# Graph layer: neighbor max aggregation, linear, ReLU, residual, layer norm

A Trainium2 kernel in raw Bass, and a series of changes to it. Each change is traced through the code, then its result is given.

Each tile of 128 nodes passes through a software pipeline of steps on five engines: ACT turns adjacency into signs and masks, PE transposes them and finds the first neighbor per chunk, and Vector finds the few remaining neighbors, which Pool gathers from `x_rows`. So that PE can fetch rows by matmul, every 128-row chunk of `x` is split into three bf16 parts in `x_parts`: ACT's `high_of` and `mid_of` write parts 0 and 1, `rest_of` and `low_of` make the remainder and part 2, and the splits run `AHEAD` = 13 chunks in front of the steps. `(t >> 4)` stands for `t // CHUNKS`, so a batch has 16 chunks and `x_parts` holds two batches. The first 12 steps and the last ones are unrolled with integer counts, those between run in a `Fori` with register counts, and counting semaphores order all engines. If any node has more extra neighbors than `SLOTS`, `crowded` sends all tiles through a slower general path.

## The inputs

The reference program's inputs, by name, type and shape:

~~~text
x: float32 [8, 2048, 256]
adj: int32 [8, 2048, 2048]
L0_gnn_W: float32 [512, 256]
L0_gnn_b: float32 [256]
~~~

## The kernel

This version passes the check below.

~~~python
from contextlib import ExitStack
import concourse.bass as bass
from concourse import mybir
P = 128
ALU = mybir.AluOpType
ACT = mybir.ActivationFunctionType
AX_X = mybir.AxisListType.X
BF16 = mybir.dt.bfloat16
F16 = mybir.dt.float16
F32 = mybir.dt.float32
I32 = mybir.dt.int32
U32 = mybir.dt.uint32
S = 25
SLOTS = 6
WORD = 16
QUARTERS = 4
PARTS = 3
UNROLL = 4
RANKS = 32
RING = 5
EPS = 1e-5
LOWEST = -3.4028234663852886e38
TRANSPOSE, PREFIX, FETCH, EXTRAS, MERGE, PROJECT, LINEAR, NORM, SCALE, STORE = 1, 2, 3, 4, 6, 7, 8, 8, 9, 10
AHEAD = 13
LEAD = 3
WARM = 12
def graph_layer(nc, x, adj, w, b, out):
    B, N, C = x.shape
    TILES = B * N // P
    CHUNKS = N // P
    CPQ = CHUNKS // QUARTERS
    PAIRS = CHUNKS // 2
    GROUPS = N // WORD
    GPC = P // WORD
    K = 2 * C // P
    x_rows = x.rearrange("b n c -> (b n) c")
    x_tiles = x.rearrange("b (t p) c -> (b t) p c", p=P)
    adj_tiles = adj.rearrange("b (t p) m -> (b t) p m", p=P)
    out_tiles = out.rearrange("b (t p) c -> (b t) p c", p=P)
    with ExitStack() as ctx:
        def sb(name, shape, dt=F32):
            return ctx.enter_context(nc.sbuf_tensor(name, shape, dt))
        def ps(name, shape, dt=F32):
            return ctx.enter_context(nc.psum_tensor(name, shape, dt))
        def sem(name):
            return ctx.enter_context(nc.semaphore(name))
        adj_t = sb("adj_t", [P, 4, N], I32)
        sign_t = sb("sign_t", [P, 2, N], BF16)
        mask_T = sb("mask_T", [P, 4, CHUNKS, P], BF16)
        first_T = sb("first_T", [P, 4, CHUNKS, P], BF16)
        g_key = sb("g_key", [P, N], F16)
        top_words = sb("top_words", [P, 2, 8], I32)
        group_id = sb("group_id", [P, 2, 8], I32)
        bits = sb("bits", [P, 2, 8, WORD], I32)
        column = sb("column", [P, 2, 8, WORD])
        found = sb("found", [P, 2, 8, WORD])
        extras = sb("extras", [P, 4, 8])
        valid = sb("valid", [P, 4, 8])
        offset = sb("offset", [P, 2, 8])
        index = sb("index", [P, 4, 8], U32)
        gathered = sb("gathered", [P, 2, SLOTS, C])
        pair_max = sb("pair_max", [P, 2, 2, C])
        half_max = sb("half_max", [P, 2, C])
        chunk_max = sb("chunk_max", [P, 4, C])
        merged = sb("merged", [P, 2, C])
        agg = sb("agg", [P, 2, C])
        x_t = sb("x_t", [P, 4, C])
        h_T = sb("h_T", [P, 2, K, P])
        y_t = sb("y_t", [P, 4, C])
        stats = sb("stats", [P, 2, 6])
        mean_var = sb("mean_var", [P, 4, 2])
        std = sb("std", [P, 4])
        rstd = sb("rstd", [P, 4])
        shift = sb("shift", [P, 4])
        out_t = sb("out_t", [P, 2, C])
        x_parts = sb("x_parts", [P, 2 * CHUNKS, PARTS, C], BF16)
        x_ahead = sb("x_ahead", [P, 4, C])
        x_rest = sb("x_rest", [P, 2, C])
        iota_i = sb("iota_i", [P, P], I32)
        ident_f = sb("ident_f", [P, P])
        ident_b = sb("ident_b", [P, P], BF16)
        first_w = sb("first_w", [P, P], BF16)
        word_i = sb("word_i", [P, GPC], I32)
        word_a = sb("word_a", [P, GPC])
        word_b = sb("word_b", [P, GPC])
        word_w = sb("word_w", [P, GPC], BF16)
        word_less = sb("word_less", [P, GPC], BF16)
        bit_of = sb("bit_of", [P, WORD], I32)
        place = sb("place", [P, WORD])
        group_row = sb("group_row", [1, GROUPS], BF16)
        ones_b = sb("ones_b", [1, P], BF16)
        ones_b3 = sb("ones_b3", [PARTS, P], BF16)
        b_split = sb("b_split", [1, PARTS, C], BF16)
        b_rest = sb("b_rest", [1, C])
        b_parts = sb("b_parts", [PARTS, C], BF16)
        ones_col = sb("ones_col", [P, 1])
        w_t = sb("w_t", [P, K, C])
        b_row = sb("b_row", [1, C])
        eps_t = sb("eps_t", [P, 1])
        own_i = sb("own_i", [P, UNROLL], I32)
        local_i = sb("local_i", [P, UNROLL], I32)
        own_f = sb("own_f", [P, UNROLL])
        local_f = sb("local_f", [P, UNROLL])
        crowded = sb("crowded", [P, 1])
        crowded_i = sb("crowded_i", [1, 1], I32)
        descending = sb("descending", [P, N], F16)
        ranks = sb("ranks", [P, RANKS], F16)
        g_valid = sb("g_valid", [P, S])
        g_offset = sb("g_offset", [P, 2, S])
        g_index = sb("g_index", [P, S], U32)
        floor = sb("floor", [P, 1])
        from_end = sb("from_end", [P, 1])
        mask_ps = ps("mask_ps", [P, 8, P], BF16)
        prefix_ps = ps("prefix_ps", [P, CPQ, P])
        fetch_ps = ps("fetch_ps", [P, 4, 2, C])
        words_ps = ps("words_ps", [P, 512])
        h_ps = ps("h_ps", [P, K, P])
        consts_landed = sem("consts_landed")
        bias_spread = sem("bias_spread")
        pool_consts = sem("pool_consts")
        dve_consts = sem("dve_consts")
        sp_gate = sem("sp_gate")
        pool_gate = sem("pool_gate")
        dve_gate = sem("dve_gate")
        act_gate = sem("act_gate")
        pe_gate = sem("pe_gate")
        adj_landed = [sem(f"adj_landed_{r}") for r in range(4)]
        ahead_landed = [sem(f"ahead_landed_{r}") for r in range(4)]
        x_landed = [sem(f"x_landed_{r}") for r in range(4)]
        rows_landed = [sem(f"rows_landed_{r}") for r in range(2)]
        out_stored = [sem(f"out_stored_{r}") for r in range(2)]
        signed = sem("signed")
        mask_full = sem("mask_full")
        mask_ready = sem("mask_ready")
        prefix_full = sem("prefix_full")
        first_ready = sem("first_ready")
        fetch_full = sem("fetch_full")
        fetch_read = sem("fetch_read")
        words_full = sem("words_full")
        words_read = sem("words_read")
        index_ready = sem("index_ready")
        agg_ready = sem("agg_ready")
        h_full = sem("h_full")
        h_ready = sem("h_ready")
        linear_full = sem("linear_full")
        y_ready = sem("y_ready")
        var_ready = sem("var_ready")
        std_ready = sem("std_ready")
        scale_ready = sem("scale_ready")
        out_ready = sem("out_ready")
        split_done = sem("split_done")
        high_ready = sem("high_ready")
        rest_ready = sem("rest_ready")
        mid_ready = sem("mid_ready")
        dve_chain = sem("dve_chain")
        flag_summed = sem("flag_summed")
        flag_ready = sem("flag_ready")
        g_desc = sem("g_desc")
        g_adj_landed = sem("g_adj_landed")
        g_x_landed = sem("g_x_landed")
        g_adj_used = sem("g_adj_used")
        g_index_ready = sem("g_index_ready")
        g_row_landed = [sem(f"g_row_landed_{r}") for r in range(RING)]
        g_rows_free = sem("g_rows_free")
        g_agg_ready = sem("g_agg_ready")
        g_transposed = sem("g_transposed")
        g_h_ready = sem("g_h_ready")
        g_linear_ready = sem("g_linear_ready")
        g_relu_ready = sem("g_relu_ready")
        g_var_ready = sem("g_var_ready")
        g_std_ready = sem("g_std_ready")
        g_scale_ready = sem("g_scale_ready")
        g_out_ready = sem("g_out_ready")
        g_out_stored = sem("g_out_stored")
        block = ctx.enter_context(nc.Block())
        def wait(eng, s, value, gate=None):
            if isinstance(value, int):
                if value > 0:
                    eng.wait_ge(s, value)
            else:
                eng.wait_ge(s, value)
                if gate is not None:
                    eng.sem_inc(gate, 1)
        def run_steps(eng, step):
            for s in range(WARM):
                step(s, s % UNROLL)
            with eng.Fori(WARM // UNROLL, TILES // UNROLL) as g:
                for u in range(UNROLL):
                    step(g * UNROLL + u, u)
            for s in range(TILES, TILES + STORE + 1):
                step(s, s % UNROLL)
        def alive(t):
            return not isinstance(t, int) or 0 <= t < TILES
        def turn(t, u, lag, ring):
            r = (u - lag) % ring
            return r, ((t - r) // ring + 1) if isinstance(t, int) else None
        def landed(eng, sems, t, u, lag, per=16, gate=None):
            ring = len(sems)
            r = (u - lag) % ring
            if isinstance(t, int):
                eng.wait_ge(sems[r], per * (t // ring + 1))
            else:
                wait(eng, sems[r], (t - r) * (per // ring) + per, gate)
        def dram(ap, t):
            if isinstance(t, int):
                return ap[t]
            return ap[bass.ds(t, 1), :, :].rearrange("a p m -> (a p) m")
        def part_of(a, k):
            if isinstance(a, int):
                return x_parts[:, a % (2 * CHUNKS), k, :]
            return x_parts[:, bass.ds(a & (2 * CHUNKS - 1), 1), k, :].rearrange("p a f -> p (a f)")
        def load_ahead(sp, a, r):
            t = a % TILES if isinstance(a, int) else a & (TILES - 1)
            wait(sp, rest_ready, a - 3, sp_gate)
            sp.dma_start(x_ahead[:, r, :], dram(x_tiles, t)).then_inc(ahead_landed[r], 16)
        @block.sync
        def _(sp):
            def load_adj(t, r):
                wait(sp, signed, QUARTERS * (t - 3), sp_gate)
                sp.dma_start(adj_t[:, r, :], dram(adj_tiles, t)).then_inc(adj_landed[r], 16)
            for a in range(4):
                load_ahead(sp, a, a)
            load_adj(0, 0)
            sp.dma_start(w_t[:], w.rearrange("(k p) n -> p k n", p=P)).then_inc(consts_landed, 16)
            sp.dma_start(b_row[:], b.rearrange("(a n) -> a n", a=1)).then_inc(consts_landed, 16)
            for t in range(1, LEAD):
                load_adj(t, t)
            sp.wait_ge(dve_consts, 1)
            sp.dma_start(b_parts[:], b_split[:]).then_inc(bias_spread, 16)
            for a in range(4, AHEAD + 1):
                load_ahead(sp, a, a % 4)
            def step(s, u):
                t = s + LEAD
                if alive(t):
                    load_adj(t, (u + LEAD) % 4)
                a = s + AHEAD + 1
                if not isinstance(s, int) or s < TILES:
                    load_ahead(sp, a, (u + AHEAD + 1) % 4)
                t = s - (PROJECT - 2)
                if alive(t):
                    wait(sp, y_ready, t - 3, sp_gate)
                    r = (u - (PROJECT - 2)) % 4
                    sp.dma_start(x_t[:, r, :], dram(x_tiles, t)).then_inc(x_landed[r], 16)
                t = s - STORE
                if alive(t):
                    wait(sp, out_ready, t + 1, sp_gate)
                    r = (u - STORE) % 2
                    sp.dma_start(dram(out_tiles, t), out_t[:, r, :]).then_inc(out_stored[r], 16)
            for s in range(WARM):
                step(s, s % UNROLL)
            with sp.Fori(WARM // UNROLL, TILES // UNROLL - 1) as g:
                for u in range(UNROLL):
                    step(g * UNROLL + u, u)
            for s in range(TILES - UNROLL, TILES + STORE + 1):
                step(s, s % UNROLL)
            for r in range(2):
                sp.wait_ge(out_stored[r], 16 * TILES // 2)
            sp.wait_ge(flag_ready, 1)
            flag = sp.value_load(crowded_i[0:1, 0:1], min_val=0, max_val=1)
            with sp.If(flag > 0):
                with sp.Fori(0, TILES) as t:
                    wait(sp, g_adj_used, t + 1, sp_gate)
                    sp.dma_start(adj_t[:, 0, :], dram(adj_tiles, t)).then_inc(g_adj_landed, 16)
                    wait(sp, g_scale_ready, t + 1, sp_gate)
                    sp.dma_start(x_t[:, 0, :], dram(x_tiles, t)).then_inc(g_x_landed, 16)
                    wait(sp, g_out_ready, t + 1, sp_gate)
                    sp.dma_start(dram(out_tiles, t), out_t[:, 0, :]).then_inc(g_out_stored, 16)
                    wait(sp, g_out_stored, 16 * (t + 1), sp_gate)
        @block.gpsimd
        def _(pool):
            chain = [0]
            def done(ins):
                chain[0] += 1
                ins.then_inc(pool_gate, 1)
                pool.wait_ge(pool_gate, chain[0])
            G = nc.gpsimd
            G.memset(ident_f[:], 0.0).then_inc(pool_gate, 1)
            G.memset(word_a[:], 0.0).then_inc(pool_gate, 1)
            G.memset(ones_b3[:], 1.0)
            G.memset(ones_b[:], 1.0)
            G.memset(ones_col[:], 1.0)
            G.memset(crowded[:], 0.0)
            G.memset(eps_t[:], EPS)
            chain[0] = 2
            pool.wait_ge(pool_gate, 2)
            done(G.affine_select(out=ident_f[:], in_=ident_f[:], compare_op=ALU.not_equal, fill=1.0, base=0,
                                 pattern=[[-1, P]], channel_multiplier=1))
            done(G.iota(iota_i[:], [[1, P]], base=0, channel_multiplier=-1))
            done(G.iota(word_i[:], [[-WORD, GPC]], base=0, channel_multiplier=1))
            done(G.iota(bits[:, 0, 0, :], [[1, WORD]], base=0, channel_multiplier=0))
            done(G.iota(bits[:, 1, :, :], [[1, GROUPS]], base=0, channel_multiplier=0))
            done(G.iota(own_i[:], [[P, UNROLL]], base=-2 * UNROLL * P, channel_multiplier=1))
            G.drain().then_inc(pool_consts, 1)
            def rest_of(a, r):
                wait(pool, split_done, a - 1, pool_gate)
                wait(pool, high_ready, a + 1, pool_gate)
                G.tensor_tensor(x_rest[:, r % 2, :], x_ahead[:, r, :], part_of(a, 0), ALU.subtract).then_inc(rest_ready, 1)
            def low_of(a, r):
                wait(pool, mid_ready, a + 1, pool_gate)
                G.tensor_tensor(part_of(a, 2), x_rest[:, r % 2, :], part_of(a, 1), ALU.subtract).then_inc(split_done, 1)
            rest_of(0, 0)
            for a in range(AHEAD):
                if a + 1 < AHEAD:
                    rest_of(a + 1, (a + 1) % 4)
                low_of(a, a % 4)
            def step(s, u):
                if not isinstance(s, int) or s < TILES:
                    rest_of(s + AHEAD, (u + AHEAD) % 4)
                t = s - EXTRAS
                if alive(t):
                    wait(pool, index_ready, t + 1, pool_gate)
                    wait(pool, agg_ready, t - 1, pool_gate)
                    r = (u - EXTRAS) % 2
                    for j in range(SLOTS):
                        if j == SLOTS // 2 and (not isinstance(s, int) or s < TILES):
                            low_of(s + AHEAD, (u + AHEAD) % 4)
                        G.indirect_dma_start(
                            out=gathered[:, r, j, :], out_offset=None, in_=x_rows[:, :],
                            in_offset=bass.IndirectOffsetOnAxis(ap=index[:, (u - EXTRAS) % 4, j:j + 1], axis=0),
                        ).then_inc(rows_landed[r], 16)
                elif not isinstance(s, int) or s < TILES:
                    low_of(s + AHEAD, (u + AHEAD) % 4)
            run_steps(pool, step)
            pool.wait_ge(flag_ready, 1)
            flag = pool.value_load(crowded_i[0:1, 0:1], min_val=0, max_val=1)
            with pool.If(flag > 0):
                G.iota(adj_t[:, 1, :], [[-1, N]], base=N, channel_multiplier=0).then_inc(g_desc, 1)
                G.iota(own_i[:, 0:1], [[0, 1]], base=-P, channel_multiplier=1).then_inc(g_desc, 1)
                with pool.Fori(0, TILES) as t:
                    wait(pool, g_index_ready, t + 1, pool_gate)
                    for j in range(S):
                        wait(pool, g_rows_free, t * S + (j + 1), pool_gate)
                        G.indirect_dma_start(
                            out=gathered[:, 0, j % RING, :], out_offset=None, in_=x_rows[:, :],
                            in_offset=bass.IndirectOffsetOnAxis(ap=g_index[:, j:j + 1], axis=0),
                        ).then_inc(g_row_landed[j % RING], 16)
        @block.vector
        def _(dve):
            V = nc.vector
            linear = h_ps.ap().rearrange("p k n -> p (k n)")[:, 0:C]
            count = [0]
            def done(ins):
                count[0] += 1
                ins.then_inc(dve_chain, 1)
                return count[0]
            def need(n):
                dve.wait_ge(dve_chain, n)
            dve.wait_ge(pool_consts, 1)
            done(V.tensor_copy(ident_b[:], ident_f[:]))
            need(done(V.tensor_scalar(found[:, 0].rearrange("p a b -> p (a b)"), iota_i[:], 0.0, -2.0, ALU.is_gt, ALU.mult)))
            done(V.tensor_tensor(first_w[:], found[:, 0].rearrange("p a b -> p (a b)"), ident_f[:], ALU.add))
            need(done(V.tensor_scalar(bits[:, 0, 1, :], bits[:, 0, 0, :], 0, None, ALU.bitwise_and)))
            need(done(V.tensor_scalar(bits[:, 0, 1, :], bits[:, 0, 1, :], GROUPS, None, ALU.bitwise_or)))
            need(done(V.tensor_tensor(bit_of[:], bits[:, 0, 1, :], bits[:, 0, 0, :], ALU.logical_shift_left)))
            done(V.tensor_scalar(place[:], bits[:, 0, 0, :], 1.0, None, ALU.add))
            need(done(V.tensor_copy(group_row[0:1, :], bits[0:1, 1].rearrange("p a b -> p (a b)"))))
            need(done(V.tensor_copy(word_b[:], word_i[:])))
            for j in range(WORD):
                need(done(V.tensor_scalar(column[:, 0, 0, 0:GPC], word_b[:], float(j), float(GROUPS << j), ALU.is_equal, ALU.mult)))
                need(done(V.tensor_tensor(word_a[:], word_a[:], column[:, 0, 0, 0:GPC], ALU.add)))
            need(done(V.tensor_copy(word_w[:], word_a[:])))
            need(done(V.tensor_scalar(word_less[:], word_a[:], -1.0, None, ALU.mult)))
            dve.wait_ge(consts_landed, 32)
            need(done(V.tensor_copy(b_split[:, 0, :], b_row[:])))
            need(done(V.tensor_tensor(b_rest[:], b_row[:], b_split[:, 0, :], ALU.subtract)))
            need(done(V.tensor_copy(b_split[:, 1, :], b_rest[:])))
            need(done(V.tensor_tensor(b_split[:, 2, :], b_rest[:], b_split[:, 1, :], ALU.subtract)))
            dve.sem_inc(dve_consts, 1)
            def restart():
                need(count[0])
                dve.sem_clear(dve_chain)
                count[0] = 0
            restart()
            def step(s, u):
                if u == 0:
                    need(done(V.tensor_scalar(own_i[:], own_i[:], UNROLL * P, None, ALU.add)))
                    done(V.tensor_copy(own_f[:], own_i[:]))
                    need(done(V.tensor_scalar(local_i[:], own_i[:], N - 1, None, ALU.bitwise_and)))
                    need(done(V.tensor_scalar(local_f[:], local_i[:], 1.0, None, ALU.add)))
                fetch, words, merge, norm, scale = s - FETCH, s - EXTRAS, s - MERGE, s - NORM, s - SCALE
                f4, e4, e2, m4, m2 = (u - FETCH) % 4, (u - EXTRAS) % 4, (u - EXTRAS) % 2, (u - MERGE) % 4, (u - MERGE) % 2
                n4, n2, s4 = (u - NORM) % 4, (u - NORM) % 2, (u - SCALE) % 4
                f2 = (u - FETCH) % 2
                step_of = {}
                def chunk_pair(i):
                    if alive(fetch):
                        wait(dve, fetch_full, PAIRS * fetch + (i + 1))
                        to, new = pair_max[:, i % 2], fetch_ps[:, i % 4]
                        if i == 0:
                            ins = V.tensor_scalar(to, new, 0.0, None, ALU.max)
                        else:
                            wait(dve, fetch_read, PAIRS * fetch + i)
                            ins = V.tensor_tensor(to, new, pair_max[:, (i - 1) % 2], ALU.max)
                        ins.then_inc(fetch_read, 1)
                def merge_slot(j):
                    if alive(merge) and j < SLOTS:
                        if j == 0:
                            landed(dve, rows_landed, merge, u, MERGE, per=16 * SLOTS)
                        else:
                            need(step_of["merge", j - 1])
                        have = chunk_max[:, m4, :] if j == 0 else merged[:, (j - 1) % 2, :]
                        to = agg[:, m2, :] if j == SLOTS - 1 else merged[:, j % 2, :]
                        ins = V.scalar_tensor_tensor(to, gathered[:, m2, j, :], valid[:, m4, j:j + 1], have, ALU.mult, ALU.max)
                        if j == SLOTS - 1:
                            ins.then_inc(agg_ready, 1)
                        else:
                            step_of["merge", j] = done(ins)
                chunk_pair(0)
                if alive(words):
                    wait(dve, words_full, words + 1, dve_gate)
                    V.max(top_words[:, e2, :], words_ps[:, 0:GROUPS]).then_inc(words_read, 1)
                merge_slot(0)
                chunk_pair(1)
                if alive(words):
                    wait(dve, words_read, words + 1)
                    a = done(V.tensor_scalar(group_id[:, e2, :], top_words[:, e2, :], GROUPS - 1, None, ALU.bitwise_and))
                    done(V.tensor_tensor(bits[:, e2], top_words[:, e2, :].unsqueeze(2).to_broadcast([P, 8, WORD]),
                                         bit_of[:].unsqueeze(1).to_broadcast([P, 8, WORD]), ALU.bitwise_and))
                merge_slot(1)
                if alive(words):
                    need(a)
                    c = done(V.scalar_tensor_tensor(column[:, e2], group_id[:, e2, :].unsqueeze(2).to_broadcast([P, 8, WORD]),
                                                    float(WORD), place[:].unsqueeze(1).to_broadcast([P, 8, WORD]),
                                                    ALU.mult, ALU.add))
                chunk_pair(2)
                merge_slot(2)
                if alive(words):
                    need(c)
                    f = done(V.scalar_tensor_tensor(found[:, e2], bits[:, e2], 0.0, column[:, e2], ALU.is_gt, ALU.mult))
                chunk_pair(3)
                if alive(words):
                    need(f)
                    e = done(V.max(extras[:, e4, :], found[:, e2].rearrange("p a b -> p (a b)")))
                if alive(norm):
                    wait(dve, linear_full, norm + 1)
                    V.scalar_tensor_tensor(y_t[:, n4, :], linear, 0.0, x_t[:, n4, :], ALU.max, ALU.add).then_inc(y_ready, 1)
                chunk_pair(4)
                if alive(words):
                    need(e)
                    v = done(V.tensor_scalar(valid[:, e4, :], extras[:, e4, :], 0.0, None, ALU.is_gt))
                    done(V.tensor_tensor(crowded[:], crowded[:], extras[:, e4, SLOTS:SLOTS + 1], ALU.max))
                merge_slot(3)
                if alive(words):
                    need(v)
                    o = done(V.scalar_tensor_tensor(offset[:, e2, :], extras[:, e4, :], local_f[:, u:u + 1],
                                                    valid[:, e4, :], ALU.subtract, ALU.mult))
                chunk_pair(5)
                if alive(words):
                    need(o)
                    V.tensor_scalar(index[:, e4, :], offset[:, e2, :], own_f[:, u:u + 1], None, ALU.add).then_inc(index_ready, 1)
                merge_slot(4)
                if alive(norm):
                    wait(dve, y_ready, norm + 1)
                    n = done(V.bn_stats(stats[:, n2, :], y_t[:, n4, :]))
                chunk_pair(6)
                merge_slot(5)
                if alive(norm):
                    need(n)
                    V.bn_aggr(mean_var[:, n4, :], stats[:, n2, :]).then_inc(var_ready, 1)
                if alive(scale):
                    wait(dve, std_ready, scale + 1)
                    r = done(V.reciprocal(rstd[:, s4:s4 + 1], std[:, s4:s4 + 1]))
                chunk_pair(7)
                if alive(scale):
                    need(r)
                    V.scalar_tensor_tensor(shift[:, s4:s4 + 1], mean_var[:, s4, 0:1], -1.0, rstd[:, s4:s4 + 1],
                                           ALU.mult, ALU.mult).then_inc(scale_ready, 1)
                if alive(fetch):
                    last = pair_max[:, (PAIRS - 1) % 2]
                    wait(dve, fetch_read, PAIRS * (fetch + 1))
                    done(V.tensor_tensor(chunk_max[:, f4, :], last[:, 0, :], last[:, 1, :], ALU.max))
                if u == UNROLL - 1:
                    restart()
            run_steps(dve, step)
            restart()
            dve.sem_inc(flag_summed, 1)
            dve.wait_ge(flag_summed, 2)
            V.tensor_scalar(crowded_i[:], words_ps[0:1, 0:1], 0.0, None, ALU.is_gt).then_inc(flag_ready, 1)
            dve.wait_ge(flag_ready, 1)
            flag = dve.value_load(crowded_i[0:1, 0:1], min_val=0, max_val=1)
            with dve.If(flag > 0):
                key = g_key[:]
                own, local = own_i[:, 0:1], local_i[:, 0:1]
                dve.wait_ge(g_desc, 2)
                need(done(V.tensor_copy(descending[:], adj_t[:, 1, :])))
                dve.sem_inc(g_adj_used, 1)
                dve.sem_inc(g_scale_ready, 1)
                dve.sem_inc(g_rows_free, RING)
                with dve.Fori(0, TILES) as t:
                    dve.sem_clear(dve_chain)
                    count[0] = 0
                    need(done(V.tensor_scalar(own, own, P, None, ALU.add)))
                    need(done(V.tensor_copy(own_f[:, 0:1], own)))
                    need(done(V.tensor_scalar(local, own, N - 1, None, ALU.bitwise_and)))
                    need(done(V.tensor_scalar(from_end[:], local, -1.0, float(N), ALU.mult, ALU.add)))
                    wait(dve, g_adj_landed, 16 * (t + 1))
                    need(done(V.scalar_tensor_tensor(key, adj_t[:, 0, :], 0.0, descending[:], ALU.not_equal, ALU.mult)))
                    dve.sem_inc(g_adj_used, 1)
                    for r in range(0, RANKS, 8):
                        need(done(V.max(ranks[:, r:r + 8], key)))
                        if r + 8 < RANKS:
                            need(done(V.match_replace(key, ranks[:, r:r + 8], key, 0.0)))
                    need(done(V.tensor_scalar(g_valid[:], ranks[:, 0:S], 0.0, None, ALU.is_gt)))
                    need(done(V.tensor_scalar(g_offset[:, 0], ranks[:, 0:S], -1.0, from_end[:, 0:1], ALU.mult, ALU.add)))
                    need(done(V.tensor_tensor(g_offset[:, 1], g_offset[:, 0], g_valid[:], ALU.mult)))
                    need(done(V.tensor_scalar(g_index[:], g_offset[:, 1], own_f[:, 0:1], None, ALU.add)))
                    dve.sem_inc(g_index_ready, 1)
                    need(done(V.tensor_scalar(floor[:], ranks[:, S:S + 1], 0.0, LOWEST, ALU.is_gt, ALU.mult)))
                    for j in range(S):
                        wait(dve, g_row_landed[j % RING], t * (16 * S // RING) + 16 * (j // RING + 1))
                        if j == 0:
                            need(done(V.tensor_scalar(agg[:, 0, :], gathered[:, 0, 0, :], g_valid[:, 0:1], floor[:, 0:1],
                                                      ALU.mult, ALU.max)))
                        else:
                            need(done(V.scalar_tensor_tensor(agg[:, 0, :], gathered[:, 0, j % RING, :], g_valid[:, j:j + 1],
                                                             agg[:, 0, :], ALU.mult, ALU.max)))
                        dve.sem_inc(g_rows_free, 1)
                    dve.sem_inc(g_agg_ready, 1)
                    wait(dve, g_relu_ready, t + 1)
                    need(done(V.tensor_tensor(y_t[:, 0, :], half_max[:, 0, :], x_t[:, 0, :], ALU.add)))
                    need(done(V.bn_stats(stats[:, 0, :], y_t[:, 0, :])))
                    need(done(V.bn_aggr(mean_var[:, 0, :], stats[:, 0, :])))
                    dve.sem_inc(g_var_ready, 1)
                    wait(dve, g_std_ready, t + 1)
                    need(done(V.reciprocal(rstd[:, 0:1], std[:, 0:1])))
                    need(done(V.scalar_tensor_tensor(shift[:, 0:1], mean_var[:, 0, 0:1], -1.0, rstd[:, 0:1], ALU.mult, ALU.mult)))
                    dve.sem_inc(g_scale_ready, 1)
        @block.tensor
        def _(pe):
            T = nc.tensor
            pe.wait_ge(pool_consts, 1)
            pe.wait_ge(dve_consts, 1)
            pe.wait_ge(consts_landed, 32)
            pe.wait_ge(bias_spread, 16)
            linear = h_ps.ap().rearrange("p k n -> p (k n)")[:, 0:C]
            def step(s, u):
                t = s - FETCH
                if isinstance(t, int):
                    step_in(s, u, t // CHUNKS % 2)
                else:
                    with pe.If((t & CHUNKS) == 0):
                        step_in(s, u, 0)
                    with pe.Else():
                        step_in(s, u, 1)
            def step_in(s, u, half):
                t = s - EXTRAS
                if alive(t):
                    r4 = (u - EXTRAS) % 4
                    wait(pe, words_read, t)
                    for c in range(CHUNKS):
                        word = words_ps[:, c * GPC:(c + 1) * GPC]
                        T.matmul(word, mask_T[:, r4, c, :], word_w[:], start=(c == 0), stop=False, skip_group_check=True)
                        T.matmul(word, first_T[:, r4, c, :], word_less[:], start=False, stop=False, skip_group_check=True)
                    T.matmul(words_ps[:, 0:GROUPS], ones_b[0:1, :], group_row[0:1, :], start=False, stop=True,
                             skip_group_check=True).then_inc(words_full, 1)
                for q in range(QUARTERS):
                    t = s - FETCH
                    if alive(t):
                        if q == 0:
                            wait(pe, split_done, (t // CHUNKS + 1 if isinstance(t, int) else (t >> 4) + 1) * CHUNKS, pe_gate)
                        wait(pe, first_ready, QUARTERS * t + (q + 1), pe_gate)
                        for i in range(2 * q, 2 * q + 2):
                            wait(pe, fetch_read, PAIRS * t + (i - 3))
                            for c in range(2 * i, 2 * i + 2):
                                for k in range(PARTS):
                                    last = T.matmul(fetch_ps[:, i % 4, c % 2, :], first_T[:, (u - FETCH) % 4, c, :],
                                                    x_parts[:, half * CHUNKS + c, k, :], start=(k == 0), stop=(k == PARTS - 1))
                            last.then_inc(fetch_full, 1)
                    t = s - TRANSPOSE
                    if alive(t):
                        wait(pe, signed, QUARTERS * t + (q + 1), pe_gate)
                        wait(pe, mask_ready, QUARTERS * t + q)
                        for c in range(q * CPQ, (q + 1) * CPQ):
                            last = T.transpose(mask_ps[:, c - q * CPQ, :], sign_t[:, (u - TRANSPOSE) % 2, c * P:(c + 1) * P], ident_b[:])
                        last.then_inc(mask_full, 1)
                    t = s - PREFIX
                    if alive(t):
                        wait(pe, first_ready, QUARTERS * t + q, pe_gate)
                        wait(pe, mask_ready, QUARTERS * t + (q + 1))
                        T.matmul(prefix_ps[:], first_w[:], mask_T[:, (u - PREFIX) % 4, q * CPQ:(q + 1) * CPQ, :],
                                 start=True, stop=True).then_inc(prefix_full, 1)
                    t = s - PROJECT
                    if alive(t) and q == 2:
                        r4, r2 = (u - PROJECT) % 4, (u - PROJECT) % 2
                        landed(pe, x_landed, t, u, PROJECT, gate=pe_gate)
                        wait(pe, y_ready, t, pe_gate)
                        wait(pe, agg_ready, t + 1, pe_gate)
                        for k in range(K):
                            src = x_t[:, r4, :] if k < K // 2 else agg[:, r2, :]
                            c = (k % (K // 2)) * P
                            last = T.transpose(h_ps[:, k, :], src[:, c:c + P], ident_f[:])
                        last.then_inc(h_full, 1)
                    t = s - LINEAR
                    if alive(t) and q == 0:
                        wait(pe, h_ready, t + 1, pe_gate)
                        for k in range(K):
                            T.matmul(linear, h_T[:, (u - LINEAR) % 2, k, :], w_t[:, k, :], start=(k == 0), stop=False)
                        T.matmul(linear, ones_b3[:], b_parts[:], start=False, stop=True).then_inc(linear_full, 1)
            run_steps(pe, step)
            pe.wait_ge(flag_summed, 1)
            T.matmul(words_ps[0:1, 0:1], crowded[:, 0:1], ones_col[:, 0:1], start=True, stop=True).then_inc(flag_summed, 1)
            pe.wait_ge(flag_ready, 1)
            flag = pe.value_load(crowded_i[0:1, 0:1], min_val=0, max_val=1)
            with pe.If(flag > 0):
                with pe.Fori(0, TILES) as t:
                    wait(pe, g_x_landed, 16 * (t + 1), pe_gate)
                    wait(pe, g_agg_ready, t + 1, pe_gate)
                    for k in range(K):
                        src = x_t[:, 0, :] if k < K // 2 else agg[:, 0, :]
                        c = (k % (K // 2)) * P
                        last = T.transpose(h_ps[:, k, :], src[:, c:c + P], ident_f[:])
                    last.then_inc(g_transposed, 1)
                    wait(pe, g_h_ready, t + 1, pe_gate)
                    for k in range(K):
                        T.matmul(linear, h_T[:, 0, k, :], w_t[:, k, :], start=(k == 0), stop=False)
                    T.matmul(linear, ones_b3[:], b_parts[:], start=False, stop=True).then_inc(g_linear_ready, 1)
        @block.scalar
        def _(act):
            A = nc.scalar
            act.wait_ge(pool_consts, 1)
            linear = h_ps.ap().rearrange("p k n -> p (k n)")[:, 0:C]
            def high_of(a, r):
                landed(act, ahead_landed, a, r, 0, gate=act_gate)
                if not isinstance(a, int) or a >= 2 * CHUNKS:
                    wait(act, fetch_full, PAIRS * (a - CHUNKS), act_gate)
                A.copy(part_of(a, 0), x_ahead[:, r, :]).then_inc(high_ready, 1)
            def mid_of(a, r):
                wait(act, rest_ready, a + 1, act_gate)
                A.copy(part_of(a, 1), x_rest[:, r % 2, :]).then_inc(mid_ready, 1)
            high_of(0, 0)
            for a in range(AHEAD):
                if a + 1 < AHEAD:
                    high_of(a + 1, (a + 1) % 4)
                mid_of(a, a % 4)
            def step(s, u):
                for q in range(QUARTERS):
                    t = s
                    if alive(t):
                        if q == 0:
                            wait(act, mask_full, QUARTERS * (t - 1), act_gate)
                            landed(act, adj_landed, t, u, 0)
                        part = slice(q * (N // QUARTERS), (q + 1) * (N // QUARTERS))
                        A.activation(sign_t[:, u % 2, part], adj_t[:, u % 4, part], ACT.Sign).then_inc(signed, 1)
                    if not isinstance(s, int) or s < TILES:
                        if q == 0:
                            high_of(s + AHEAD, (u + AHEAD) % 4)
                        if q == 2:
                            mid_of(s + AHEAD, (u + AHEAD) % 4)
                    t = s - TRANSPOSE
                    if alive(t):
                        if q == 0:
                            wait(act, words_full, t - 3, act_gate)
                        wait(act, mask_full, QUARTERS * t + (q + 1))
                        A.activation(mask_T[:, (u - TRANSPOSE) % 4, q * CPQ:(q + 1) * CPQ, :], mask_ps[:, 0:CPQ, :],
                                     ACT.Abs).then_inc(mask_ready, 1)
                    t = s - PREFIX
                    if alive(t):
                        wait(act, prefix_full, QUARTERS * t + (q + 1))
                        A.activation(first_T[:, (u - PREFIX) % 4, q * CPQ:(q + 1) * CPQ, :], prefix_ps[:],
                                     ACT.Relu).then_inc(first_ready, 1)
                    t = s - PROJECT
                    if alive(t) and q == 3:
                        wait(act, h_full, t + 1)
                        A.copy(h_T[:, (u - PROJECT) % 2], h_ps[:]).then_inc(h_ready, 1)
                t = s - NORM
                if alive(t):
                    r4 = (u - NORM) % 4
                    wait(act, var_ready, t + 1)
                    A.activation(std[:, r4:r4 + 1], mean_var[:, r4, 1:2], ACT.Sqrt, bias=eps_t[:, 0:1]).then_inc(std_ready, 1)
                t = s - SCALE
                if alive(t):
                    r4, r2 = (u - SCALE) % 4, (u - SCALE) % 2
                    if not isinstance(t, int):
                        wait(act, out_stored[r2], (t - r2) * 8)
                    elif t >= 2:
                        act.wait_ge(out_stored[r2], 16 * (t // 2))
                    wait(act, scale_ready, t + 1)
                    A.activation(out_t[:, r2, :], y_t[:, r4, :], ACT.Identity, bias=shift[:, r4:r4 + 1],
                                 scale=rstd[:, r4:r4 + 1]).then_inc(out_ready, 1)
            run_steps(act, step)
            act.wait_ge(flag_ready, 1)
            flag = act.value_load(crowded_i[0:1, 0:1], min_val=0, max_val=1)
            with act.If(flag > 0):
                for r in range(2):
                    act.wait_ge(out_stored[r], 16 * TILES // 2)
                with act.Fori(0, TILES) as t:
                    wait(act, g_transposed, t + 1)
                    A.copy(h_T[:, 0], h_ps[:]).then_inc(g_h_ready, 1)
                    wait(act, g_linear_ready, t + 1)
                    A.activation(half_max[:, 0, :], linear, ACT.Relu).then_inc(g_relu_ready, 1)
                    wait(act, g_var_ready, t + 1)
                    A.activation(std[:, 0:1], mean_var[:, 0, 1:2], ACT.Sqrt, bias=eps_t[:, 0:1]).then_inc(g_std_ready, 1)
                    wait(act, g_scale_ready, t + 2)
                    A.activation(out_t[:, 0, :], y_t[:, 0, :], ACT.Identity, bias=shift[:, 0:1],
                                 scale=rstd[:, 0:1]).then_inc(g_out_ready, 1)
_INS = ["x", "adj", "L0_gnn_W", "L0_gnn_b"]
def kernel(**inputs):
    import numpy as _np
    import concourse.bacc as _bacc
    from concourse import mybir as _mybir
    from concourse.bass_utils import run_bass_kernel_spmd as _run
    nc = _bacc.Bacc("TRN2", target_bir_lowering=False, num_devices=1)
    arrays, args = {}, []
    for name in _INS:
        a = _np.ascontiguousarray(inputs[name])
        arrays[f"in_{name}"] = a
        args.append(nc.dram_tensor(f"in_{name}", a.shape, _mybir.dt.from_np(a.dtype), kind="ExternalInput").ap())
    shape = inputs["x"].shape
    args.append(nc.dram_tensor("out_0", shape, _mybir.dt.float32, kind="ExternalOutput").ap())
    graph_layer(nc, *args)
    r = _run(nc, [arrays], core_ids=[0])
    return r.results[0]["out_0"]
~~~

## The check

Each version is built for the chip and then run in the instruction-level simulator with its race detector on. The run must end, and the outputs must be finite and agree with the reference within bounds. A version can fail by a data race (a PSUM bank conflict among them), a semaphore race, a deadlock, NaN or inf, wrong values, a read of memory that it has not written, or a refusal by the build. The simulator fills memory that was never written with NaN and refuses most reads of bytes that still belong to an earlier tile.

## Change 1, to the kernel above

~~~diff
--- before.py
+++ after.py
@@ -11,7 +11,7 @@
 I32 = mybir.dt.int32
 U32 = mybir.dt.uint32
 S = 25
-SLOTS = 6
+SLOTS = 5
 WORD = 16
 QUARTERS = 4
 PARTS = 3
@@ -209,6 +209,15 @@
             if isinstance(a, int):
                 return x_parts[:, a % (2 * CHUNKS), k, :]
             return x_parts[:, bass.ds(a & (2 * CHUNKS - 1), 1), k, :].rearrange("p a f -> p (a f)")
+        def rest_of(eng, a, r):
+            gate = pool_gate if eng is nc.gpsimd else None
+            wait(eng, split_done, a - 1, gate)
+            wait(eng, high_ready, a + 1, gate)
+            eng.tensor_tensor(x_rest[:, r % 2, :], x_ahead[:, r, :], part_of(a, 0), ALU.subtract).then_inc(rest_ready, 1)
+        def low_of(eng, a, r):
+            gate = pool_gate if eng is nc.gpsimd else None
+            wait(eng, mid_ready, a + 1, gate)
+            eng.tensor_tensor(part_of(a, 2), x_rest[:, r % 2, :], part_of(a, 1), ALU.subtract).then_inc(split_done, 1)
         def load_ahead(sp, a, r):
             t = a % TILES if isinstance(a, int) else a & (TILES - 1)
             wait(sp, rest_ready, a - 3, sp_gate)
@@ -291,35 +300,20 @@
             done(G.iota(bits[:, 1, :, :], [[1, GROUPS]], base=0, channel_multiplier=0))
             done(G.iota(own_i[:], [[P, UNROLL]], base=-2 * UNROLL * P, channel_multiplier=1))
             G.drain().then_inc(pool_consts, 1)
-            def rest_of(a, r):
-                wait(pool, split_done, a - 1, pool_gate)
-                wait(pool, high_ready, a + 1, pool_gate)
-                G.tensor_tensor(x_rest[:, r % 2, :], x_ahead[:, r, :], part_of(a, 0), ALU.subtract).then_inc(rest_ready, 1)
-            def low_of(a, r):
-                wait(pool, mid_ready, a + 1, pool_gate)
-                G.tensor_tensor(part_of(a, 2), x_rest[:, r % 2, :], part_of(a, 1), ALU.subtract).then_inc(split_done, 1)
-            rest_of(0, 0)
-            for a in range(AHEAD):
-                if a + 1 < AHEAD:
-                    rest_of(a + 1, (a + 1) % 4)
-                low_of(a, a % 4)
             def step(s, u):
                 if not isinstance(s, int) or s < TILES:
-                    rest_of(s + AHEAD, (u + AHEAD) % 4)
+                    rest_of(nc.gpsimd, s + AHEAD, (u + AHEAD) % 4)
+                    low_of(nc.gpsimd, s + AHEAD, (u + AHEAD) % 4)
                 t = s - EXTRAS
                 if alive(t):
                     wait(pool, index_ready, t + 1, pool_gate)
                     wait(pool, agg_ready, t - 1, pool_gate)
                     r = (u - EXTRAS) % 2
                     for j in range(SLOTS):
-                        if j == SLOTS // 2 and (not isinstance(s, int) or s < TILES):
-                            low_of(s + AHEAD, (u + AHEAD) % 4)
                         G.indirect_dma_start(
                             out=gathered[:, r, j, :], out_offset=None, in_=x_rows[:, :],
                             in_offset=bass.IndirectOffsetOnAxis(ap=index[:, (u - EXTRAS) % 4, j:j + 1], axis=0),
                         ).then_inc(rows_landed[r], 16)
-                elif not isinstance(s, int) or s < TILES:
-                    low_of(s + AHEAD, (u + AHEAD) % 4)
             run_steps(pool, step)
             pool.wait_ge(flag_ready, 1)
             flag = pool.value_load(crowded_i[0:1, 0:1], min_val=0, max_val=1)
@@ -371,6 +365,11 @@
                 dve.sem_clear(dve_chain)
                 count[0] = 0
             restart()
+            rest_of(nc.vector, 0, 0)
+            for a in range(AHEAD):
+                if a + 1 < AHEAD:
+                    rest_of(nc.vector, a + 1, (a + 1) % 4)
+                low_of(nc.vector, a, a % 4)
             def step(s, u):
                 if u == 0:
                     need(done(V.tensor_scalar(own_i[:], own_i[:], UNROLL * P, None, ALU.add)))
@@ -556,8 +555,10 @@
                 for q in range(QUARTERS):
                     t = s - FETCH
                     if alive(t):
-                        if q == 0:
-                            wait(pe, split_done, (t // CHUNKS + 1 if isinstance(t, int) else (t >> 4) + 1) * CHUNKS, pe_gate)
+                        if isinstance(t, int):
+                            wait(pe, split_done, t // CHUNKS * CHUNKS + (q + 1) * CPQ)
+                        elif q == 0:
+                            wait(pe, split_done, ((t >> 4) + 1) * CHUNKS, pe_gate)
                         wait(pe, first_ready, QUARTERS * t + (q + 1), pe_gate)
                         for i in range(2 * q, 2 * q + 2):
                             wait(pe, fetch_read, PAIRS * t + (i - 3))
@@ -644,7 +645,7 @@
                     if not isinstance(s, int) or s < TILES:
                         if q == 0:
                             high_of(s + AHEAD, (u + AHEAD) % 4)
-                        if q == 2:
+                        if q == 1:
                             mid_of(s + AHEAD, (u + AHEAD) % 4)
                     t = s - TRANSPOSE
                     if alive(t):
~~~

The change lowers `SLOTS` to 5, moves the first `AHEAD` splits from Pool to Vector, issues `low_of` ahead of the gathers, moves `mid_of` to `q == 1`, and gives PE's static steps per-quarter `split_done` targets. Two things are to be checked: whether Pool's first `rest_of` and `low_of` are ordered after Vector's last `low_of`, and whether each `split_done` count implies that the `x_rest` and `x_parts` data it guards are finished.

Pool's first step issues `rest_of(nc.gpsimd, s + AHEAD, (u + AHEAD) % 4)` and then `low_of` for chunk 13. The first waits for `split_done` of `a - 1` = 12, which is Vector's `low_of` through chunk 11. The second waits only for `mid_ready` of 14. ACT makes its middle parts in order, so that count says chunk 12's middle part exists; it does not say that Vector's `low_of` for chunk 12 has run. No Pool wait up to there names that instruction, so Vector's increment for chunk 12 and Pool's for chunk 13 are unordered.

In step 1, `rest_of` for chunk 14 waits for `split_done` of 13. Thirteen Vector increments meet it, and so do twelve from Vector plus Pool's own. In the second case chunk 14 writes `x_rest[:, r % 2, :]` in slot 0 while Vector may still be reading chunk 12 from slot 0. The count no longer names the finished chunks. The wait at 13 is a semaphore race.

Verdict: it fails with a semaphore race.

Result: the version failed with a semaphore race.

~~~text
SemaphoreRace: Pool (I-457) waits for semaphore $144 split_done >= 13, which can be met by DVE (I-1295) (incremented it to 13) and also by Pool (I-455) (incremented it to 14): on hardware the wait may pass after either.
~~~

## Change 2, to the kernel above

~~~diff
--- before.py
+++ after.py
@@ -556,8 +556,10 @@
                 for q in range(QUARTERS):
                     t = s - FETCH
                     if alive(t):
-                        if q == 0:
-                            wait(pe, split_done, (t // CHUNKS + 1 if isinstance(t, int) else (t >> 4) + 1) * CHUNKS, pe_gate)
+                        if isinstance(t, int):
+                            wait(pe, split_done, t // CHUNKS * CHUNKS + (q + 1) * CPQ)
+                        elif q == 0:
+                            wait(pe, split_done, ((t >> 4) + 1) * CHUNKS, pe_gate)
                         wait(pe, first_ready, QUARTERS * t + (q + 1), pe_gate)
                         for i in range(2 * q, 2 * q + 2):
                             wait(pe, fetch_read, PAIRS * t + (i - 3))
~~~

In PE's static steps the change replaces the single wait on `split_done` for a whole batch of `CHUNKS` with one wait per quarter, and leaves the loop's wait as it was. Two things are to be checked: whether each quarter's target covers every `x_parts` chunk which that quarter's matmuls read, and whether increments of `split_done` arrive in chunk order, so that a count identifies the chunks finished.

Quarter `q` runs `for i in range(2 * q, 2 * q + 2)` with two chunks per pair, so it reads chunks 4q to 4q + 3 of the tile's batch. The static target is `t // CHUNKS * CHUNKS + (q + 1) * CPQ`: for tiles 0 to 8 that is 4, 8, 12 and 16, exactly one more than the last chunk read. After the loop the targets stay at or below `TILES`, while Pool makes `TILES` + 13 splits. The loop still asks for the whole batch at `q == 0`.

Only Pool's `low_of` increments `split_done`, and it is issued in chunk order. The Trainium skill's GPSIMD page states that each core starts an instruction after its share of the previous one, and that completion needs all eight cores; so chunk a + 1 cannot complete before chunk a. `low_of` waits for `mid_ready` of a + 1, `mid_of` for `rest_ready`, and `rest_of` for `high_ready`, so the count covers parts 0 and 1 too. Chunk 15 belongs to step 2 on Pool and ACT, before PE's first fetch in step 3, so no wait circles back.

Verdict: it passes the check.

Result: the version passed the check.

## Change 3, to the kernel above

This one passes the check and is taken as given; some later changes start from it.

~~~diff
--- before.py
+++ after.py
@@ -209,6 +209,15 @@
             if isinstance(a, int):
                 return x_parts[:, a % (2 * CHUNKS), k, :]
             return x_parts[:, bass.ds(a & (2 * CHUNKS - 1), 1), k, :].rearrange("p a f -> p (a f)")
+        def rest_of(eng, a, r):
+            gate = pool_gate if eng is nc.gpsimd else None
+            wait(eng, split_done, a - 1, gate)
+            wait(eng, high_ready, a + 1, gate)
+            eng.tensor_tensor(x_rest[:, r % 2, :], x_ahead[:, r, :], part_of(a, 0), ALU.subtract).then_inc(rest_ready, 1)
+        def low_of(eng, a, r):
+            gate = pool_gate if eng is nc.gpsimd else None
+            wait(eng, mid_ready, a + 1, gate)
+            eng.tensor_tensor(part_of(a, 2), x_rest[:, r % 2, :], part_of(a, 1), ALU.subtract).then_inc(split_done, 1)
         def load_ahead(sp, a, r):
             t = a % TILES if isinstance(a, int) else a & (TILES - 1)
             wait(sp, rest_ready, a - 3, sp_gate)
~~~

## Change 4, on top of change 3

~~~diff
--- before.py
+++ after.py
@@ -11,7 +11,7 @@
 I32 = mybir.dt.int32
 U32 = mybir.dt.uint32
 S = 25
-SLOTS = 6
+SLOTS = 5
 WORD = 16
 QUARTERS = 4
 PARTS = 3
@@ -300,35 +300,21 @@
             done(G.iota(bits[:, 1, :, :], [[1, GROUPS]], base=0, channel_multiplier=0))
             done(G.iota(own_i[:], [[P, UNROLL]], base=-2 * UNROLL * P, channel_multiplier=1))
             G.drain().then_inc(pool_consts, 1)
-            def rest_of(a, r):
-                wait(pool, split_done, a - 1, pool_gate)
-                wait(pool, high_ready, a + 1, pool_gate)
-                G.tensor_tensor(x_rest[:, r % 2, :], x_ahead[:, r, :], part_of(a, 0), ALU.subtract).then_inc(rest_ready, 1)
-            def low_of(a, r):
-                wait(pool, mid_ready, a + 1, pool_gate)
-                G.tensor_tensor(part_of(a, 2), x_rest[:, r % 2, :], part_of(a, 1), ALU.subtract).then_inc(split_done, 1)
-            rest_of(0, 0)
-            for a in range(AHEAD):
-                if a + 1 < AHEAD:
-                    rest_of(a + 1, (a + 1) % 4)
-                low_of(a, a % 4)
+            pool.wait_ge(split_done, AHEAD)
             def step(s, u):
                 if not isinstance(s, int) or s < TILES:
-                    rest_of(s + AHEAD, (u + AHEAD) % 4)
+                    rest_of(nc.gpsimd, s + AHEAD, (u + AHEAD) % 4)
+                    low_of(nc.gpsimd, s + AHEAD, (u + AHEAD) % 4)
                 t = s - EXTRAS
                 if alive(t):
                     wait(pool, index_ready, t + 1, pool_gate)
                     wait(pool, agg_ready, t - 1, pool_gate)
                     r = (u - EXTRAS) % 2
                     for j in range(SLOTS):
-                        if j == SLOTS // 2 and (not isinstance(s, int) or s < TILES):
-                            low_of(s + AHEAD, (u + AHEAD) % 4)
                         G.indirect_dma_start(
                             out=gathered[:, r, j, :], out_offset=None, in_=x_rows[:, :],
                             in_offset=bass.IndirectOffsetOnAxis(ap=index[:, (u - EXTRAS) % 4, j:j + 1], axis=0),
                         ).then_inc(rows_landed[r], 16)
-                elif not isinstance(s, int) or s < TILES:
-                    low_of(s + AHEAD, (u + AHEAD) % 4)
             run_steps(pool, step)
             pool.wait_ge(flag_ready, 1)
             flag = pool.value_load(crowded_i[0:1, 0:1], min_val=0, max_val=1)
@@ -380,6 +366,11 @@
                 dve.sem_clear(dve_chain)
                 count[0] = 0
             restart()
+            rest_of(nc.vector, 0, 0)
+            for a in range(AHEAD):
+                if a + 1 < AHEAD:
+                    rest_of(nc.vector, a + 1, (a + 1) % 4)
+                low_of(nc.vector, a, a % 4)
             def step(s, u):
                 if u == 0:
                     need(done(V.tensor_scalar(own_i[:], own_i[:], UNROLL * P, None, ALU.add)))
@@ -565,8 +556,10 @@
                 for q in range(QUARTERS):
                     t = s - FETCH
                     if alive(t):
-                        if q == 0:
-                            wait(pe, split_done, (t // CHUNKS + 1 if isinstance(t, int) else (t >> 4) + 1) * CHUNKS, pe_gate)
+                        if isinstance(t, int):
+                            wait(pe, split_done, t // CHUNKS * CHUNKS + (q + 1) * CPQ)
+                        elif q == 0:
+                            wait(pe, split_done, ((t >> 4) + 1) * CHUNKS, pe_gate)
                         wait(pe, first_ready, QUARTERS * t + (q + 1), pe_gate)
                         for i in range(2 * q, 2 * q + 2):
                             wait(pe, fetch_read, PAIRS * t + (i - 3))
@@ -653,7 +646,7 @@
                     if not isinstance(s, int) or s < TILES:
                         if q == 0:
                             high_of(s + AHEAD, (u + AHEAD) % 4)
-                        if q == 2:
+                        if q == 1:
                             mid_of(s + AHEAD, (u + AHEAD) % 4)
                     t = s - TRANSPOSE
                     if alive(t):
~~~

The change moves the first `AHEAD` splits to Vector, makes Pool wait for them, sets `SLOTS` to 5, issues `low_of` before the gathers, moves `mid_of` to `q == 1`, and waits per quarter on PE's static steps. Two things are to be checked: whether Pool's `wait_ge(split_done, AHEAD)` orders its splits after all of Vector's, and whether `low_of` ahead of the gathers closes no cycle of waits.

Vector issues `low_of` for chunks 0 to 12, which is 13 increments of `split_done`. `pool.wait_ge(split_done, AHEAD)` stands before Pool's first step with `AHEAD` = 13, and Pool has no earlier increment, so it passes only when all of Vector's are in. Pool then adds chunk 13 onward, and PE's static targets 4, 8, 12 and 16 name chunks in order. Vector reaches its splits after `dve.sem_inc(dve_consts, 1)`, so SP can load chunks 4 to 12 for them.

In Pool step s, `low_of` of chunk s + 13 waits for ACT's `mid_of` at `q == 1`. Before it, ACT needs Vector's step s - 1 and PE's first quarter of step s. That quarter needs `fetch_read` of at most 8t - 2 for t = s - 3, again Vector step s - 1, and at most s + 13 splits, made by Pool step s - 1. Vector step s - 1 merges tile s - 7, gathered in Pool step s - 3. The gathers behind `low_of` are in none of these, so no circle forms. Five gathers give the 80 that `per=16 * SLOTS` expects, and `RING` is 5.

Verdict: it passes the check.

Result: the version passed the check.

## Change 5, on top of change 3

~~~diff
--- before.py
+++ after.py
@@ -11,7 +11,7 @@
 I32 = mybir.dt.int32
 U32 = mybir.dt.uint32
 S = 25
-SLOTS = 6
+SLOTS = 5
 WORD = 16
 QUARTERS = 4
 PARTS = 3
@@ -321,14 +321,10 @@
                     wait(pool, agg_ready, t - 1, pool_gate)
                     r = (u - EXTRAS) % 2
                     for j in range(SLOTS):
-                        if j == SLOTS // 2 and (not isinstance(s, int) or s < TILES):
-                            low_of(s + AHEAD, (u + AHEAD) % 4)
                         G.indirect_dma_start(
                             out=gathered[:, r, j, :], out_offset=None, in_=x_rows[:, :],
                             in_offset=bass.IndirectOffsetOnAxis(ap=index[:, (u - EXTRAS) % 4, j:j + 1], axis=0),
                         ).then_inc(rows_landed[r], 16)
-                elif not isinstance(s, int) or s < TILES:
-                    low_of(s + AHEAD, (u + AHEAD) % 4)
             run_steps(pool, step)
             pool.wait_ge(flag_ready, 1)
             flag = pool.value_load(crowded_i[0:1, 0:1], min_val=0, max_val=1)
@@ -653,7 +649,7 @@
                     if not isinstance(s, int) or s < TILES:
                         if q == 0:
                             high_of(s + AHEAD, (u + AHEAD) % 4)
-                        if q == 2:
+                        if q == 1:
                             mid_of(s + AHEAD, (u + AHEAD) % 4)
                     t = s - TRANSPOSE
                     if alive(t):
~~~

The change sets `SLOTS` to 5, removes both calls of `low_of` from Pool's `step`, and moves ACT's `mid_of` from `q == 2` to `q == 1`. Two things are to be checked: whether `split_done` still reaches every count that `rest_of` and PE wait for after the first `AHEAD` chunks, and whether five slots of `gathered` suffice for the merge and for the ring of `RING` rows.

The only increment of `split_done` in Pool's program is in `low_of`, and the sole call left is in the opening loop over `range(AHEAD)`, giving 13. The outer-scope `low_of` is never called. Pool's `step` still issues `rest_of(s + AHEAD, (u + AHEAD) % 4)`, which waits for `a - 1`: step 0 needs 12, step 1 needs 13, and step 2, for chunk 15, needs 14. The count stays at 13 and Pool stops there.

`rest_ready` then stands at 15: 13 from the opening and two from steps 0 and 1. ACT's `mid_of` for chunk 15, at `q == 1` of step 2, waits for 16 and stops before that quarter's `Abs`. `mask_ready` is 4 for tile 0 plus 1, so PE's tile 1 transposes at `q == 2`, which need 6, stop as well. PE never reaches the fetch of step 3, and Vector waits there for `fetch_full` of 1.

Five slots are no fault: `j < SLOTS` skips the sixth merge, and `j % RING` stays below 5. Part 2 of chunks from 13 on is also never written, but PE halts before reading it. All engines starve on the missing fourteenth split.

Verdict: it deadlocks.

Result: the version deadlocked.

~~~text
DeadlockException: Deadlock detected!
simulate(): machine quiescent with 23 timeline(s) still parked — deadlock:
  core 0 I-1220: parked on SemWait { wait: SyncWait { sync_type: semaphore, id: 130, ant_name: Some("fetch_full"), wait_mode: sem_ge_imm, wait_value: Some(1), wait_reg: None }, receive_overhead_ns: 7 }
  core 0 I-1222: parked on DeviceAcquire { device: Engine { engine: DVE, component: WAIT_STAGE }, role: OTHER, parts: DeviceParts { mask: 65535, mode: 0 } }
  core 0 I-2642: parked on DeviceAcquire { device: Engine { engine: PE, component: WAIT_STAGE }, role: OTHER, parts: DeviceParts { mask: 65535, mode: 0 } }
  core 0 I-2642: parked on SemWait { wait: SyncWait { sync_type: semaphore, id: 127, ant_name: Some("mask_ready"), wait_mode: sem_ge_imm, wait_value: Some(6), wait_reg: None }, receive_overhead_ns: 29 }
[cut]
~~~

## Change 6, to the kernel above

~~~diff
--- before.py
+++ after.py
@@ -318,8 +318,6 @@
                             out=gathered[:, r, j, :], out_offset=None, in_=x_rows[:, :],
                             in_offset=bass.IndirectOffsetOnAxis(ap=index[:, (u - EXTRAS) % 4, j:j + 1], axis=0),
                         ).then_inc(rows_landed[r], 16)
-                elif not isinstance(s, int) or s < TILES:
-                    low_of(s + AHEAD, (u + AHEAD) % 4)
             run_steps(pool, step)
             pool.wait_ge(flag_ready, 1)
             flag = pool.value_load(crowded_i[0:1, 0:1], min_val=0, max_val=1)
~~~

The change removes the `elif` branch in Pool's `step` that called `low_of` when the step had no gather to issue. Two things are to be checked: whether `low_of` is still issued once for every chunk, including those of the steps before `EXTRAS`, and whether `split_done` still reaches the counts on which `rest_of` and PE's fetch matmuls wait.

`low_of` remains in Pool's opening loop, for chunks 0 to 12, and inside the gather loop at `j == SLOTS // 2`. The gather loop runs only under `if alive(t):` with `t = s - EXTRAS` and `EXTRAS` = 4. In steps 0 to 3 that tile is negative, so nothing issues `low_of` for chunks 13 to 16. The first step that could issue one is step 4, for chunk 17.

`split_done` is therefore 13 when the steps begin. `rest_of` waits for `a - 1`: chunk 13 needs 12, chunk 14 needs 13, and chunk 15, in step 2, needs 14. Pool blocks there, two steps short of step 4, the first place from which another increment could come. `rest_ready` stays at 13 + 2 = 15, so ACT's `mid_of` for chunk 15, at `q == 2` of step 2, waits for 16 without end. ACT has raised `mask_ready` to 4 + 2 = 6, and PE's tile 1 transposes at `q == 3` need 7. PE never starts the step 3 fetch, and Vector sits at `fetch_full` of 1. Every engine is blocked behind Pool's own missing increment.

Verdict: it deadlocks.

Result: the version deadlocked.

~~~text
DeadlockException: Deadlock detected!
simulate(): machine quiescent with 20 timeline(s) still parked — deadlock:
  core 0 I-1344: parked on SemWait { wait: SyncWait { sync_type: semaphore, id: 130, ant_name: Some("fetch_full"), wait_mode: sem_ge_imm, wait_value: Some(1), wait_reg: None }, receive_overhead_ns: 7 }
  core 0 I-1346: parked on DeviceAcquire { device: Engine { engine: DVE, component: WAIT_STAGE }, role: OTHER, parts: DeviceParts { mask: 65535, mode: 0 } }
  core 0 I-2807: parked on DeviceAcquire { device: Engine { engine: PE, component: WAIT_STAGE }, role: OTHER, parts: DeviceParts { mask: 65535, mode: 0 } }
  core 0 I-2807: parked on SemWait { wait: SyncWait { sync_type: semaphore, id: 127, ant_name: Some("mask_ready"), wait_mode: sem_ge_imm, wait_value: Some(7), wait_reg: None }, receive_overhead_ns: 29 }
[cut]
~~~
